# A change to a kernel

A Trainium2 kernel in raw Bass. Each change is traced through the code before it is run; then its result is given, and at the end why.

## The inputs

From the reference program:

~~~python
kernel_name = 'mk_gnn_ffn_d1_gnn_r32_7e50d7'
~~~

The reference program's inputs, by name, type and shape:

~~~text
x: float32 [3125, 256]
src: int32 [50000]
dst: int32 [50000]
L0_gnn_conv_weight: float32 [256, 256]
L0_gnn_conv_bias: float32 [256]
L0_gnn_self_weight: float32 [256, 256]
L0_gnn_bias: float32 [256]
L0_gnn_gamma: float32 [256]
L0_gnn_beta: float32 [256]
L0_ffn_gate_w: float32 [256, 8]
L0_ffn_gate_b: float32 [8]
L0_ffn_w1: float32 [8, 256, 1024]
L0_ffn_b1: float32 [8, 1024]
L0_ffn_w2: float32 [8, 1024, 256]
L0_ffn_b2: float32 [8, 256]
~~~

## The kernel

This version passes the check below. Parts that the changes do not touch are left out, as marked.

~~~python
from contextlib import ExitStack
from math import ceil
import concourse.bass as bass
from concourse import mybir
ALU = mybir.AluOpType
ACT = mybir.ActivationFunctionType
AX_X = mybir.AxisListType.X
F32 = mybir.dt.float32
F32R = mybir.dt.float32r
BF16 = mybir.dt.bfloat16
I32 = mybir.dt.int32
NT = 25
TB = 3
# ... lines 14 to 17 left out
AB = 4
HB = 4
EPS = 1e-5
ROUND = 12582912.0
PACK = 4096
NOWHERE = 1.0e6
FLT_MAX = 3.4028234663852886e38
CAPACITY_FACTOR = 1.25
INFINITE = 1.0e4
LG = 4
CREDIT = 3
T_BANKS = (5, 6, 7)
COUNTS = {14: 0, 20: 1}
# ... lines 31 to 36 stand in the diff
    E = src.shape[0]
    NX, _, F = w1.shape
    NP = N // NT
    NCH = E // NP
    KD = D // 128
    KF = F // 128
    CAP = max(1, ceil(CAPACITY_FACTOR * N / NX))
    SLOTS = 512
    SP4 = ceil(CAP / 4)
    SC = 4 * SP4
    TOK, PRB, RES = D, D + 1, D + 4
    ROW = RES + D
    GRP = 100
    ROWE = E // GRP
    BLK = 250
    NB = ROWE // BLK
    HALVES = ((0, KD * F), (KD * F, KD * F + KF * D))
# ... lines 54 to 57 left out
    CHUNKS = N // CN
# ... lines 59 to 62 left out
    MIDW = CN // 2
    TOP = PACK - 1
    SEGS = ceil(CPT / SEG)
# ... lines 66 to 71 stand in the diff
        return "pool" if t // TX >= 1 and t % TX >= 2 else "act"
    def h2_count(who, tiles):
        return sum(owner(t) == who for t in range(tiles))
    assert NT * NP == N and NCH * NP == E and SC <= SLOTS and NX % 2 == 0 and LN2 % 2 == 0
    assert CHUNKS * CN == N and CPT * CN == NP and CG * NP == CHUNKS and NB * BLK == ROWE and GRP * ROWE == E
    assert N < PACK - 1 and (N + CN) * PACK < 2 ** 24 and CG <= 6 and CN < WIDE - 1
    table = nc.dram_tensor("message_table", (N, D), F32).ap()
    keys = nc.dram_tensor("edge_keys", (E,), F32).ap()
    slots = nc.dram_tensor("dispatched_rows", (NX * SLOTS, ROW), F32).ap()
    with ExitStack() as ctx:
        def sb(name, shape, dt=F32):
            return ctx.enter_context(nc.sbuf_tensor(name, shape, dt))
        def sem(name):
            return ctx.enter_context(nc.semaphore(name))
# ... lines 86 to 96 left out
            def place(self, name, shape, dt=F32):
                size = 2 if dt == BF16 else 4
                for n in shape[1:]:
                    size *= n
                t = nc.alloc_sbuf_tensor_at(name, shape, dt, offset=self.at)
                self.at += ceil(size / 32) * 32
                assert self.at <= self.end, name
                return t
        XY = Part("xy", "xy").place("XY", [NP, NT, ROW])
        Y = XY[:, :, 0:D]
        X = XY[:, :, RES:ROW]
        Z = Part("z", "z").place("Z", [NP, NT, D])
        YS = Part("y", "y").place("YS", [NP, NT, 2, D], F32R)
        p = Part("a", "a")
        A = [p.place(f"A{b}", [NP, NT, NP], F32R) for b in range(2)]
        p = Part("oh", "oh")
        OHR = [p.place(f"OHR{b}", [128, CPT, LN2], BF16) for b in range(2)]
# ... lines 114 to 116 left out
        edges = p.place("edges", [GRP, 2, ROWE], I32)
# ... lines 118 to 128 left out
        kr_bf = p.place("kr_bf", [NP, CG, SPAN], BF16)
        kv_bf = p.place("kv_bf", [NP, CG, SPAN], BF16)
# ... lines 131 to 136 stand in the diff
        wcs_lo = p.place("wcs_lo", [128, KD, 2 * D], F32R)
        h = p.place("h", [NP, HB, D])
# ... lines 139 to 141 left out
        fx_i = p.place("fx_i", [NP, 2, NCH], I32)
# ... lines 143 to 148 left out
        fx_idx = p.place("fx_idx", [NP, 1], I32)
        fx_loc = p.place("fx_loc", [NP, NT])
        p = Part("a", "oh")
        hid_hi = p.place("hid_hi", [128, KF, SC], F32R)
        hid_lo = p.place("hid_lo", [128, KF, SC], F32R)
        buf_hi = p.place("buf_hi", [128, KD, SC], F32R)
        buf_lo = p.place("buf_lo", [128, KD, SC], F32R)
        fin_b = p.place("fin_b", [SP4, 4 * D])
# ... lines 157 to 162 left out
        raw = p.place("raw", [128, KD * F + KF * D])
        w_hi, w_lo = [], []
        px = Part("xy", "xy")
# ... lines 166 to 172 stand in the diff
        R = p.place("R", [SP4, 2, 4, D])
        tail = p.place("tail", [SP4, 2, 4, ROW - D])
        yb = p.place("yb", [SP4, 2, 4, D])
        def w1_of(a):
            return a[:, 0:KD * F].rearrange("p (k f) -> p k f", k=KD)
        def w2_of(a):
            return a[:, KD * F:].rearrange("p (k d) -> p k d", k=KF)
        empty = sb("empty", [SP4, 1, ROW])
        ident = sb("ident", [128, 128])
# ... lines 182 to 195 left out
        wg = sb("wg", [128, KD, NX])
        rows = sb("rows", [NP, 4, D])
# ... lines 198 to 203 stand in the diff
        rT2 = sb("rT2", [128, CHUNKS, 2], BF16)
        vT2 = sb("vT2", [128, CHUNKS, 2], BF16)
        found = sb("found", [NP, 1])
        flag = sb("flag", [1, 1], I32)
# ... lines 208 to 216 left out
        hT = sb("hT", [128, TB, KD, NP])
        dev = sb("dev", [NP, 2, 2, D])
# ... lines 219 to 225 stand in the diff
        H_BANKS, W_BANKS = (0, 1), (2, 3)
        V_BANK, W_BANK, R_BANK, G_BANK = 4, 5, 6, 7
        P_BANKS = (4, 5)
        W_AT, RV_AT, DEG_AT, Y_AT = 4, 7, 12, 15
        ROOTS = {2: 2, 7: 3, 12: 4}
        consts, ident_ready, search_consts = (sem(s) for s in ("consts", "ident_ready", "search_consts"))
        x_ld = [sem(f"x_ld{g}") for g in range(XG)]
        dst_ld, src_ld, wcs_ld, rows_ld, gate_ld, b1_ld, b2_ld = (
            sem(s) for s in ("dst_ld", "src_ld", "wcs_ld", "rows_ld", "gate_ld", "b1_ld", "b2_ld"))
        passed = sem("passed")
        pool_step = sem("pool_step")
        dve_step = sem("dve_step")
        past_ready, in_ready, dst_r_ready, blocks_summed, first_ready = (
            sem(s) for s in ("past_ready", "in_ready", "dst_r_ready", "blocks_summed", "first_ready"))
        key_ready, keys_stored, spans_gathered = (sem(s) for s in ("key_ready", "keys_stored", "spans_gathered"))
# ... lines 241 to 260 left out
        fx_staged, fx_located, fx_gathered, fx_onehot, fx_mm, fx_added, fx_acc = (
            sem(s) for s in ("fx_staged", "fx_located", "fx_gathered", "fx_onehot", "fx_mm", "fx_added", "fx_acc"))
        bn_scale, bnstd, bn_rows, bn_part, x2_ready = (
            sem(s) for s in ("bn_scale", "bnstd", "bn_rows", "bn_part", "x2_ready"))
        out_init = sem("out_init")
        var2_ready, std2_ready, nmr2_ready, h2_turned, h2T_ready = (
            sem(s) for s in ("var2_ready", "std2_ready", "nmr2_ready", "h2_turned", "h2T_ready"))
        h2_ready = {who: sem(f"h2_ready_{who}") for who in ("act", "pool", "dve")}
        logits_done, logits_copied, logits_turned = (
            sem(s) for s in ("logits_done", "logits_copied", "logits_turned"))
        shifted, exped, picked, counted, slots_ready, probs_ready, scattered = (
            sem(s) for s in ("shifted", "exped", "picked", "counted", "slots_ready", "probs_ready", "scattered"))
        raw_ld = [sem(f"raw_ld{half}") for half in range(2)]
        w_hi_ready, w_lo_ready = sem("w_hi_ready"), sem("w_lo_ready")
        r_ld = [sem(f"r_ld{b}") for b in range(2)]
        tail_ld = [sem(f"tail_ld{b}") for b in range(2)]
# ... lines 277 to 285 stand in the diff
        def hold(eng, s, n):
            eng.wait_ge(s, n)
            eng.sem_inc(passed, 1)
        def past(n):
            return n + CREDIT
        def flat(a):
            return a.rearrange("p a d -> p (a d)")
        def seg_chunks(s):
# ... lines 294 to 299 stand in the diff
        def _(sp):
            for c, (v, ready) in enumerate(((dst, dst_ld), (src, src_ld))):
                sp.dma_start(edges[:, c], v.rearrange("(p n) -> p n", p=GRP)).then_inc(ready, 16)
            xt = x.rearrange("(t p) d -> p t d", p=NP)
            def load_x(g):
                for a, z in split(NP, NSPLIT):
                    sp.dma_start(X[a:z, g * TX:(g + 1) * TX, :], xt[a:z, g * TX:(g + 1) * TX, :]).then_inc(x_ld[g], 16)
            for g in range(2):
                load_x(g)
            sp.wait_ge(key_ready, 1)
            sp.dma_start(keys.rearrange("(p n) -> p n", p=GRP), key[:]).then_inc(keys_stored, 16)
            for g in range(2, XG):
                load_x(g)
            for c, v in enumerate((conv_b, self_b, gamma, beta)):
                sp.dma_start(rows[:, c], v.rearrange("(a d) -> a d", a=1).to_broadcast([NP, D])).then_inc(rows_ld, 16)
# ... lines 315 to 320 stand in the diff
                rows_of = slots[e * SLOTS:e * SLOTS + SC, :].rearrange("(p j) c -> p j c", j=4)
                for a, z in split(SP4, SSPLIT):
                    sp.dma_start(rows_of[a:z], empty[a:z].to_broadcast([z - a, 4, ROW])).then_inc(empties_stored, 16)
            def weights(e, first=False):
                sources = (w1[one(e)].rearrange("a (k p) f -> p (a k) f", p=128),
                           w2[one(e)].rearrange("a (k p) d -> p (a k) d", p=128))
                for half, (place, source) in enumerate(zip((w1_of(raw), w2_of(raw)), sources)):
                    if not first:
                        sp.wait_ge(w_hi_ready, 2 * e - 1 + half)
                        sp.wait_ge(w_lo_ready, 2 * e - 1 + half)
                    sp.dma_start(place, source).then_inc(raw_ld[half], 16)
            def load_rows(e, b):
                rows_of = slots[bass.ds(e * SLOTS, SC), 0:D].rearrange("(p j) c -> p j c", j=4)
                for a, z in split(SP4, SSPLIT):
                    sp.dma_start(R[a:z, b], rows_of[a:z]).then_inc(r_ld[b], 16)
            def load_tail(e, b):
                rows_of = slots[bass.ds(e * SLOTS, SC), D:ROW].rearrange("(p j) c -> p j c", j=4)
                for a, z in split(SP4, SSPLIT):
                    sp.dma_start(tail[a:z, b], rows_of[a:z]).then_inc(tail_ld[b], 16)
            sp.wait_ge(sums_done, 1)
            weights(0, True)
            ot = out.rearrange("(t p) d -> p t d", p=NP)
            for g in range(XG):
                sp.wait_ge(x2_ready, g + 1)
                for a, z in split(NP, NSPLIT):
                    sp.dma_start(ot[a:z, g * TX:(g + 1) * TX, :],
                                 X[a:z, g * TX:(g + 1) * TX, :]).then_inc(out_init, 16)
            weights(1)
            sp.wait_ge(scattered, 16 * NT)
            for b in range(2):
                load_rows(b, b)
# ... lines 352 to 378 stand in the diff
        def _(pool):
            pool.iota(baserow[:], [[CN, CHUNKS]], base=0, channel_multiplier=0,
# ... lines 381 to 385 left out
            pool.memset(ident[:], 0.0).then_inc(pool_step, 1)
# ... lines 387 to 389 left out
            pool.memset(ones[:], 1.0).then_inc(consts, 1)
            pool.memset(eps[:], EPS).then_inc(consts, 1)
            pool.wait_ge(pool_step, 4)
            pool.affine_select(out=ident[:], in_=ident[:], compare_op=ALU.not_equal, fill=1.0, base=0,
# ... lines 394 to 396 left out
            pool.affine_select(out=upper[:], in_=upper[:], compare_op=ALU.is_ge, fill=0.0, base=0,
                               pattern=[[1, NP]], channel_multiplier=-1).then_inc(consts, 1)
            pool.iota(lane_r[:], [[1, LN2]], base=-MIDR, channel_multiplier=0,
                      allow_small_or_imprecise_dtypes=True).then_inc(consts, 1)
            pool.memset(lane_v[:], 0.0).then_inc(pool_step, 1)
            pool.wait_ge(pool_step, 5)
            pool.iota(lane_v[:, 0:NP], [[WIDE * PACK, NT], [PACK, CN]], base=-MIDW * PACK, channel_multiplier=0,
                      allow_small_or_imprecise_dtypes=True).then_inc(consts, 1)
            pool.iota(lane[:], [[1, NP]], base=0, channel_multiplier=0,
                      allow_small_or_imprecise_dtypes=True).then_inc(consts, 1)
            pool.iota(tile0[:], [[NP, NT]], base=0, channel_multiplier=0,
                      allow_small_or_imprecise_dtypes=True).then_inc(consts, 1)
            pool.iota(tokid[:], [[NP, NT]], base=0, channel_multiplier=1,
                      allow_small_or_imprecise_dtypes=True).then_inc(consts, 1)
# ... lines 411 to 416 stand in the diff
                if t >= HB:
                    pool.wait_ge(h_turned, t - HB + 1)
                pool.tensor_scalar(h[:, t % HB], X[:, t, :], mv[:, t, 0:1], rstd[:, t:t + 1],
                                   ALU.subtract, ALU.mult).then_inc(h_ready, 1)
            pool.wait_ge(first_ready, 1)
            pool.wait_ge(keys_stored, 16)
            for g in range(CG):
                pool.indirect_dma_start(
                    out=kg[:, g, :], out_offset=None, in_=keys.rearrange("(a n) -> a n", a=1),
                    in_offset=bass.IndirectOffsetOnAxis(ap=first_i[:, g:g + 1], axis=1)).then_inc(spans_gathered, 16)
# ... lines 427 to 454 left out
            with pool.If(late > 0):
# ... lines 456 to 461 left out
                with pool.Fori(0, NCH) as c:
                    hold(pool, fx_staged, c + 1)
                    pool.indirect_dma_start(
                        out=fx_G[:], out_offset=None, in_=table,
                        in_offset=bass.IndirectOffsetOnAxis(ap=fx_idx[:, 0:1], axis=0)).then_inc(fx_gathered, 16)
# ... lines 467 to 474 left out
            for t in range(NT):
                if owner(t) == "pool":
                    pool.wait_ge(nmr2_ready, t // TX + 1)
                    pool.tensor_scalar(Y[:, t, :], X[:, t, :], rstd[:, t:t + 1], nmr[:, t:t + 1],
                                       ALU.mult, ALU.add).then_inc(h2_ready["pool"], 1)
            for n, (t0, t1) in enumerate(ROUTES):
# ... lines 481 to 485 left out
                for t in range(t0, t1):
                    if t == 0:
                        pool.wait_ge(empties_stored, 32 * NX)
                    pool.indirect_dma_start(
# ... lines 490 to 516 stand in the diff
                act.dma_start(wcs[:, k, 0:D], conv_w[k * 128:(k + 1) * 128, :]).then_inc(wcs_ld, 16)
                act.dma_start(wcs[:, k, D:2 * D], self_w[k * 128:(k + 1) * 128, :]).then_inc(wcs_ld, 16)
            act.wait_ge(search_consts, NSEARCH)
# ... lines 520 to 522 left out
            act.activation(wcs_hi[:], wcs[:], ACT.Copy).then_inc(wcs_hi_ready, 1)
            act.wait_ge(consts, NCONST)
# ... lines 525 to 528 left out
            def layernorm(t):
                if t >= HB:
                    act.wait_ge(h_turned, t - HB + 1)
                act.activation(h[:, t % HB], X[:, t, :], ACT.Identity, bias=nmr[:, t:t + 1],
                               scale=rstd[:, t:t + 1]).then_inc(h_ready, 1)
# ... lines 534 to 555 left out
            for t in range(NT):
# ... lines 557 to 561 left out
                if t == W_AT + 1:
                    act.wait_ge(w_turned, 1)
                    act.activation(wT[:, 0:4 * NP], PS[:, W_BANK, 0:4 * NP], ACT.Copy)
                    act.activation(wT[:, 4 * NP:], PS[:, G_BANK, 0:NP], ACT.Copy).then_inc(wT_ready, 1)
                if t == RV_AT + 1:
                    act.wait_ge(rv_turned, 1)
                    pairs(rT2[:, 0:4 * NP], R_BANK, 0, 4 * NP)
                    pairs(rT2[:, 4 * NP:], G_BANK, NP, NP).then_inc(rT_ready, 1)
# ... lines 570 to 575 stand in the diff
                if t >= Y_AT:
                    if scaled == 0:
# ... lines 578 to 598 left out
            for t in range(NT):
# ... lines 600 to 602 left out
                if t == 1:
                    act.wait_ge(b1_turned, 1)
                    act.activation(b1c[:], PS[:, R_BANK, 0:NX * KF], ACT.Copy).then_inc(b1_ready, 1)
# ... lines 606 to 609 left out
            act.wait_ge(flag_ready, 1)
            late = act.value_load(flag[0:1, 0:1], min_val=0, max_val=E)
# ... lines 612 to 621 stand in the diff
            def copy_h2T(t):
                act.wait_ge(h2_turned, t + 1)
                if t >= TB:
                    act.wait_ge(logits_done, t - TB + 1)
                act.activation(hT[:, t % TB], PS[:, T_BANKS[t % TB], 0:KD * NP].rearrange("p (k n) -> p k n", k=KD),
                               ACT.Copy).then_inc(h2T_ready, 1)
# ... lines 628 to 645 left out
            for g in range(XG):
# ... lines 647 to 653 left out
                    act.wait_ge(nmr2_ready, g + 1)
                for t in range(g * TX, (g + 1) * TX):
# ... lines 656 to 662 stand in the diff
                copy_logits(q)
            exp_part(len(ROUTES) - 1)
            act.wait_ge(b1_ready, 1)
            def high_rows(e):
                act.wait_ge(r_turned, e + 1)
                act.activation(buf_hi[:], PS[:, 0:KD, 0:SC], ACT.Copy).then_inc(buf_hi_ready, 1)
# ... lines 669 to 695 stand in the diff
                for j in range(NB):
                    pe.matmul(PS[0:NP, G_BANK, g:g + 1], past_b[:, j, g * NP:(g + 1) * NP], ones_bf[0:GRP, 0:1],
# ... lines 698 to 700 left out
            for g in range(CG):
                for j in range(NB):
                    mm = pe.matmul(PS[0:NP, V_BANK + g // 2, g % 2 * BLK:(g % 2 + 1) * BLK],
                                   in_b[:, j, g * NP:(g + 1) * NP], dst_r[:, j * BLK:(j + 1) * BLK],
                                   start=(j == 0), stop=(j == NB - 1))
            mm.then_inc(blocks_summed, 1)
            pe.wait_ge(ident_ready, 2)
            idn = ident[0:NP, 0:NP]
            def turn_h(t):
# ... lines 710 to 712 left out
                for c in range(KD):
                    mm = pe.transpose(PS[:, H_BANKS[t % 2], c * NP:(c + 1) * NP], h[:, t % HB, c * 128:(c + 1) * 128], idn)
                mm.then_inc(h_turned, 1)
            def times_w(t):
# ... lines 717 to 724 left out
                for c in range(KD):
                    mm = pe.matmul(o, hT_lo[:, t % 2, c], wcs_hi[:, c], start=False, stop=(c == KD - 1))
# ... lines 727 to 733 left out
            for t in range(NT):
# ... lines 735 to 746 left out
                if t == DEG_AT:
                    pe.wait_ge(ohw_ready, 1)
                    for n in range(NT):
                        mm = pe.matmul(PS[0:NP, W_BANK, n:n + 1],
# ... lines 751 to 753 left out
            def build(t, s):
# ... lines 755 to 761 left out
                for i, c in enumerate(seg_chunks(s)):
                    mm = pe.matmul(PS[0:NP, n % AB, i * NP:(i + 1) * NP], OHR[t % 2][:, c, 0:NP],
                                   OHV[t % 2][:, c, 0:NP], start=True, stop=True)
                mm.then_inc(a_built, 1)
            def aggregate(t):
                order = [q for q in range(NT) if q != t] + [t]
                o = PS[0:NP, P_BANKS[t % 2], 0:2 * D]
                for i, q in enumerate(order):
# ... lines 770 to 779 left out
                    mm = pe.matmul(o, A[t % 2][:, q, :], YS[:, q].rearrange("p c d -> p (c d)"), start=(i == 0),
# ... lines 781 to 807 left out
            for c in range(2):
                mm = pe.matmul(PS[0:NP, 2 + c, 0:D], ones[:], acc[:, c], start=True, stop=True)
            mm.then_inc(sums_done, 1)
            pe.wait_ge(gate_ld, 32)
            def turn_h2(t):
# ... lines 813 to 815 left out
                for k in range(KD):
                    mm = pe.transpose(PS[:, T_BANKS[t % TB], k * NP:(k + 1) * NP], Y[:, t, k * 128:(k + 1) * 128], idn)
                mm.then_inc(h2_turned, 1)
            def logits(t):
# ... lines 820 to 823 left out
                for k in range(KD):
                    mm = pe.matmul(PS[0:NX, E_BANKS[q % 2], n * NP:(n + 1) * NP], wg[:, k], hT[:, t % TB, k],
                                   start=(k == 0), stop=(k == KD - 1))
                mm.then_inc(logits_done, 1)
            def turn_logits(q):
                pe.wait_ge(logits_copied, q + 1)
                for t in range(LG * q, min(NT, LG * (q + 1))):
                    bank = next(b for b, (_, t1) in zip(L_BANKS, ROUTES) if t < t1)
                    mm = pe.transpose(PS[0:NP, bank, t * NX:(t + 1) * NX],
                                      lgT[:, q % 2, (t % LG) * NP:(t % LG + 1) * NP], ident[0:NX, 0:NX])
                mm.then_inc(logits_turned, 1)
            def count_tokens(n):
# ... lines 836 to 839 left out
                for t in range(t1 - 1):
                    a = max(t + 1, t0)
                    mm = pe.matmul(counts[:, a:t1], ones_bf[0:NP], pick[:, t].unsqueeze(1).to_broadcast([NP, t1 - a, NX]),
                                   start=False, stop=(t == t1 - 2), skip_group_check=True)
                mm.then_inc(counted, 1)
            for t in range(NT):
                turn_h2(t)
                if t >= TB - 1:
                    done = t - TB + 1
                    logits(done)
                    if done % LG == 1 and done >= LG:
                        turn_logits(done // LG - 1)
# ... lines 852 to 854 left out
                logits(t)
# ... lines 856 to 877 stand in the diff
                        pe.matmul(PS[:, 2 + f % 2, 0:SC], h[:, k, cols], buf_lo[:, k], start=False, stop=False)
# ... lines 879 to 911 stand in the diff
            def link(ins):
# ... lines 913 to 921 stand in the diff
                link(ins)
                for t in range(g * TX, (g + 1) * TX):
                    ins = dve.bn_aggr(mv[:, t], stats[:, t])
                ins.then_inc(ready, 1)
# ... lines 926 to 944 left out
            for j in range(NB):
                ins = dve.tensor_scalar(past_b[:, j], baserow[:], ends[:, j, 1:2], None, ALU.is_gt)
            ins.then_inc(past_ready, 1)
            dve.wait_ge(past_ready, 1)
            for j in range(NB):
                ins = dve.scalar_tensor_tensor(out=in_b[:, j], in0=baserow[:], scalar=ends[:, j, 0:1], in1=past_b[:, j],
# ... lines 951 to 957 left out
            for g in range(CG):
                ins = dve.tensor_scalar(less[:, g], PS[0:NP, V_BANK + g // 2, g % 2 * BLK:(g % 2 + 1) * BLK],
# ... lines 960 to 1001 left out
            for w in range(CN):
                ins = dve.tensor_scalar(OHW[:, :, w], wT[:], float((w - MIDW) * PACK), None, ALU.is_equal)
                if w == CN - 1:
                    ins.then_inc(ohw_ready, 1)
# ... lines 1006 to 1014 left out
            dve.tensor_scalar(rstd1[:], rstd[:], 1.0, None, ALU.add).then_inc(nmr_ready, 1)
            dve.wait_ge(degsqrt, 1)
# ... lines 1017 to 1022 stand in the diff
                if t >= 2:
                    dve.wait_ge(a_built, SEGS * (t - 1))
                for half in range(2):
                    ins = onehot_half(t, half)
                ins.then_inc(onehots, 1)
            def onehot_half(t, half):
                oh, numbers, lanes = ((OHR, rT2, lane_r), (OHV, vT2, lane_v))[half]
                return dve.tensor_tensor(
                    oh[t % 2][:].rearrange("e c (l u) -> e c l u", u=2),
                    numbers[:, t * CPT:(t + 1) * CPT, :].unsqueeze(2).to_broadcast([128, CPT, LN2 // 2, 2]),
                    lanes[:].rearrange("e (l u) -> e l u", u=2).unsqueeze(1).to_broadcast([128, CPT, LN2 // 2, 2]),
# ... lines 1034 to 1093 left out
            with dve.If(late > 0):
# ... lines 1095 to 1121 left out
                for t in range(NT):
                    ins = dve.scalar_tensor_tensor(out=Z[:, t, :], in0=Y[:, t, :], scalar=dinv[:, t:t + 1],
# ... lines 1124 to 1163 left out
            def scale_and_shift(g):
                piece = Y[:, g * TX:(g + 1) * TX, :]
                link(dve.tensor_tensor(piece, piece, bnr[:, 2].unsqueeze(1).to_broadcast([NP, TX, D]), ALU.mult))
                link(dve.tensor_tensor(piece, piece, bnr[:, 3].unsqueeze(1).to_broadcast([NP, TX, D]), ALU.add))
            scale_and_shift(0)
            for g in range(XG):
# ... lines 1170 to 1172 left out
                dve.scalar_tensor_tensor(out=X[:, a:z, :], in0=Y[:, a:z, :], scalar=0.0, in1=X[:, a:z, :],
                                         op0=ALU.max, op1=ALU.add).then_inc(x2_ready, 1)
                dve.wait_ge(x2_ready, g + 1)
                layer_stats(g, var2_ready)
                if g >= 1:
                    layer_norms(g - 1)
# ... lines 1179 to 1184 stand in the diff
                def wide(a):
                    return a.unsqueeze(2).to_broadcast([NP, t1 - t0, NX])
# ... lines 1187 to 1190 left out
                dve.tensor_tensor(t8a[:, t0:t1], logit, wide(best), ALU.subtract).then_inc(shifted, 1)
# ... lines 1192 to 1195 left out
            def place(n):
                t0, t1 = ROUTES[n]
                chosen, place, lost = (v25[:, c, t0:t1] for c in range(1, 4))
                work, picks = lg[:, t0:t1], pick[:, t0:t1]
                dve.wait_ge(picked, n + 1)
                dve.wait_ge(counted, n + 1)
                link(dve.tensor_tensor(work, counts[:, t0:t1], picks, ALU.mult))
                link(dve.tensor_reduce(place, work, AX_X, ALU.add))
                dve.tensor_scalar(lost, place, float(CAP), NOWHERE, ALU.is_gt, ALU.mult)
                link(dve.scalar_tensor_tensor(out=place, in0=chosen, scalar=-float(SLOTS), in1=place,
                                              op0=ALU.mult, op1=ALU.add))
                dve.scalar_tensor_tensor(out=slot_i[:, t0:t1], in0=place, scalar=float(NX * SLOTS - 1), in1=lost,
                                         op0=ALU.add, op1=ALU.add).then_inc(slots_ready, 1)
            def probabilities(n):
                t0, t1 = ROUTES[n]
                dve.wait_ge(exped, n + 1)
                link(dve.tensor_reduce(v25[:, 4, t0:t1], t8b[:, t0:t1], AX_X, ALU.add))
                dve.reciprocal(XY[:, t0:t1, PRB], v25[:, 4, t0:t1]).then_inc(probs_ready, 1)
# ... lines 1214 to 1217 left out
            for t in range(NT):
                if owner(t) == "dve":
# ... lines 1220 to 1229 stand in the diff
                probabilities(n)
            def low_rows(e):
# ... lines 1232 to 1293 stand in the diff
def kernel(**inputs):
    import numpy as np
# ... lines 1296 to 1299 left out
    for name in INPUTS:
        a = np.ascontiguousarray(inputs[name])
# ... lines 1302 to 1308 left out
~~~

## The check

Each version is built for the chip and then run in the instruction-level simulator with its race detector on. The run must end, and the outputs must be finite and agree with the reference within bounds. A version can fail by a data race, a semaphore race, a deadlock, NaN or inf, wrong values, a read of memory that it has not written, or a refusal by the build. The simulator fills memory that was never written with NaN and refuses most reads of bytes that still belong to an earlier tile. The race detector takes semaphore waits and drains, with what follows from them, as order. Queue order serves between TensorE's matmuls and transposes, except in the row-tile case below; on another engine it does not order a compute instruction's write after an earlier compute instruction's read, whatever the distance. It also counts as data races, when nothing orders them, two engines on one PSUM bank and 32-partition quadrant, reads included; two matmuls from different row tiles of one tiling mode into one bank and quadrant; and two Pool instructions in which different Q7 cores both read or both write the same 16 partitions, the cores being counted from each operand's start partition. A wait on an engine's compute instruction covers its earlier compute instructions. Most reads of SBUF or PSUM bytes last written under another tensor's name are refused, padding included.

## Change 1, to the kernel above

~~~diff
--- before.py
+++ after.py
@@ -31,6 +31,7 @@
 EXPS = {15: 0, 21: 1}
 E_BANKS = (4, 1)
 L_BANKS = (2, 3, 2)
+LAST_BANKS = (0, 1, 6, 7)
 def gnn_then_moe(nc, x, src, dst, conv_w, conv_b, self_w, self_b, gamma, beta,
                  gate_w, gate_b, w1, b1, w2, b2, out):
     N, D = x.shape
@@ -66,6 +67,7 @@
     LN2 = NP + 1
     SPREAD = 3
     NSPLIT, SSPLIT = 112, 112
+    LO_AT = 32
     def owner(t):
         if t // TX == XG - 1:
             return "dve"
@@ -131,6 +133,7 @@
         kw_bf = p.place("kw_bf", [NP, CG, SPAN], BF16)
         wT = p.place("wT", [128, CHUNKS], BF16)
         OHW = p.place("OHW", [128, CHUNKS, CN], BF16)
+        b2raw = p.place("b2raw", [LO_AT + NX, D])
         p = Part("a", "a")
         wcs = p.place("wcs", [128, KD, 2 * D])
         wcs_hi = p.place("wcs_hi", [128, KD, 2 * D], F32R)
@@ -166,7 +169,7 @@
         for b, q in enumerate((p, px)):
             w_hi.append(q.place(f"w_hi{b}", [128, KD * F + KF * D], F32R))
             w_lo.append(q.place(f"w_lo{b}", [128, KD * F + KF * D], F32R))
-        b2row = px.place("b2row", [SP4, NX, D])
+        v25 = p.place("v25", [NP, 5, NT])
         hid = px.place("hid", [128, 2, SC])
         fin_a = px.place("fin_a", [SP4, 4 * D])
         p = Part("z", "z")
@@ -198,6 +201,8 @@
         gb = sb("gb", [NX, 1])
         b1r = sb("b1r", [NX * KF, 128])
         b1c = sb("b1c", [128, NX * KF])
+        b2x = sb("b2x", [LO_AT + NX, D], F32R)
+        pick_b2 = sb("pick_b2", [LO_AT + NX, NX], F32R)
         within = sb("within", [NP, CG])
         first = sb("first", [NP, CG])
         first_i = sb("first_i", [NP, CG], I32)
@@ -219,7 +224,6 @@
         acc = sb("acc", [NP, 2, D])
         shift = sb("shift", [NP, D])
         bnr = sb("bnr", [NP, 4, D])
-        v25 = sb("v25", [NP, 5, NT])
         slot_i = sb("slot_i", [NP, NT], I32)
         tok_i = sb("tok_i", [SP4, 2, 4], I32)
         PS = ctx.enter_context(nc.psum_tensor("PS", [128, 8, 512], F32))
@@ -277,9 +281,11 @@
         r_turned, buf_hi_ready, buf_lo_ready, hid_done, hid_relu, hid_hi_ready, hid_lo_ready = (
             sem(s) for s in ("r_turned", "buf_hi_ready", "buf_lo_ready", "hid_done", "hid_relu", "hid_hi_ready",
                              "hid_lo_ready"))
-        ffn_done, y_copied, y_ready, yb_free = (sem(s) for s in ("ffn_done", "y_copied", "y_ready", "yb_free"))
+        ffn_done, y_copied, y_ready, finish_step = (
+            sem(s) for s in ("ffn_done", "y_copied", "y_ready", "finish_step"))
+        b2_zeroed, b2_hi_ready, b2_ready = sem("b2_zeroed"), sem("b2_hi_ready"), sem("b2_ready")
         placed = [sem(f"placed{b}") for b in range(2)]
-        NCONST, NSEARCH = 10, 4
+        NCONST, NSEARCH = 11, 4
         block = ctx.enter_context(nc.Block())
         def one(n):
             return bass.ds(n, 1)
@@ -294,6 +300,10 @@
             return range(s * SEG, min(CPT, (s + 1) * SEG))
         def split(count, at):
             return ((0, at), (at, count))
+        def result(e, j):
+            if e == NX - 1:
+                return PS[0:SP4, LAST_BANKS[j], 0:D]
+            return PS[0:SP4, 4 + 2 * (e % 2) + j // 2, j % 2 * D:(j % 2 + 1) * D]
         seg_before = {SPREAD * s: s for s in range(SEGS)}
         assert max(seg_before) < NT
         @block.sync
@@ -315,6 +325,9 @@
             sp.dma_start(wg[:], gate_w.rearrange("(k p) e -> p k e", p=128)).then_inc(gate_ld, 16)
             sp.dma_start(gb[:], gate_b.rearrange("(e a) -> e a", a=1)).then_inc(gate_ld, 16)
             sp.dma_start(b1r[:], b1.rearrange("e (f p) -> (e f) p", p=128)).then_inc(b1_ld, 16)
+            sp.wait_ge(b2_zeroed, 1)
+            for a in (0, LO_AT):
+                sp.dma_start(b2raw[a:a + NX], b2).then_inc(b2_ld, 16)
             sp.wait_ge(consts, NCONST)
             sp.wait_ge(y_hi_ready, NT)
             for e in range(NX):
@@ -352,27 +365,12 @@
             for b in range(2):
                 load_tail(b, b)
             sp.wait_ge(out_init, 32 * XG)
-            for a, z in split(SP4, SSPLIT):
-                sp.dma_start(b2row[a:z], b2.rearrange("(a e) d -> a e d", a=1)
-                             .to_broadcast([z - a, NX, D])).then_inc(b2_ld, 16)
-            def inputs(e, b):
+            for e in range(2, NX):
                 sp.wait_ge(r_turned, e - 1)
-                load_rows(e, b)
+                load_rows(e, e % 2)
                 weights(e)
-            def tokens(e, i, b):
-                sp.wait_ge(y_ready, e - 1)
-                load_tail(e, b)
-                sp.wait_ge(placed[b], 64 * i)
-                sp.sem_inc(yb_free, 1)
-            inputs(2, 0)
-            with sp.Fori(1, NX // 2 - 1) as i:
-                inputs(2 * i + 1, 1)
-                tokens(2 * i, i, 0)
-                inputs(2 * i + 2, 0)
-                tokens(2 * i + 1, i, 1)
-            inputs(NX - 1, 1)
-            for b in range(2):
-                tokens(NX - 2 + b, NX // 2 - 1, b)
+                sp.wait_ge(y_ready, 4 * (e - 1))
+                load_tail(e, e % 2)
             for b in range(2):
                 sp.wait_ge(placed[b], 16 * 4 * (NX // 2))
         @block.gpsimd
@@ -411,6 +409,10 @@
             pool.iota(rank[:], [[0, NT], [-1, NX]], base=NX, channel_multiplier=0,
                       allow_small_or_imprecise_dtypes=True).then_inc(consts, 1)
             pool.memset(empty[:, :, TOK], NOWHERE).then_inc(consts, 1)
+            pool.memset(b2raw[:], 0.0).then_inc(b2_zeroed, 1)
+            pool.wait_ge(ident_ready, 1)
+            pool.tensor_tensor(pick_b2[:], ident[0:LO_AT + NX, 0:NX], ident[0:LO_AT + NX, LO_AT:LO_AT + NX],
+                               ALU.add).then_inc(consts, 1)
             def layernorm(t):
                 if t % TX == 0:
                     pool.wait_ge(rstd_ready, t // TX + 1)
@@ -490,27 +492,14 @@
                         out=slots, out_offset=bass.IndirectOffsetOnAxis(ap=slot_i[:, t:t + 1], axis=0),
                         in_=XY[:, t, :], in_offset=None,
                         bounds_check=NX * SLOTS - 1, oob_is_err=False).then_inc(scattered, 16)
-            pool.wait_ge(scattered, 16 * NT)
             pool.wait_ge(out_init, 32 * XG)
-            def low_parts(e, b):
-                for half, (a, z) in enumerate(HALVES):
-                    hold(pool, w_hi_ready, 2 * e + half + 1)
-                    pool.tensor_tensor(w_lo[b][:, a:z], raw[:, a:z], w_hi[b][:, a:z].bitcast(F32),
-                                       ALU.subtract).then_inc(w_lo_ready, 1)
-            def place_rows(e, b):
-                hold(pool, y_ready, e + 1)
+            for e in range(NX):
                 for j in range(4):
+                    pool.wait_ge(y_ready, 4 * e + j + 1)
                     pool.indirect_dma_start(
-                        out=out, out_offset=bass.IndirectOffsetOnAxis(ap=tok_i[:, b, j:j + 1], axis=0),
-                        in_=yb[:, b, j, :], in_offset=None,
-                        bounds_check=N - 1, oob_is_err=False).then_inc(placed[b], 16)
-            low_parts(1, 1)
-            with pool.Fori(1, NX // 2) as i:
-                for b in range(2):
-                    low_parts(2 * i + b, b)
-                    place_rows(2 * i - 2 + b, b)
-            place_rows(NX - 2, 0)
-            place_rows(NX - 1, 1)
+                        out=out, out_offset=bass.IndirectOffsetOnAxis(ap=tok_i[:, e % 2, j:j + 1], axis=0),
+                        in_=yb[:, e % 2, j, :], in_offset=None,
+                        bounds_check=N - 1, oob_is_err=False).then_inc(placed[e % 2], 16)
         @block.scalar
         def _(act):
             for k in range(KD):
@@ -570,6 +559,9 @@
                 if t == RV_AT + 2:
                     pairs(vT2[:, 0:4 * NP], V_BANK, 0, 4 * NP)
                     pairs(vT2[:, 4 * NP:], G_BANK, 2 * NP, NP).then_inc(vT_ready, 1)
+                if t == W_AT + 2:
+                    act.wait_ge(b2_ld, 32)
+                    act.activation(b2x[:], b2raw[:], ACT.Copy).then_inc(b2_hi_ready, 1)
                 if t == DEG_AT:
                     act.wait_ge(deg_counted, 1)
                     act.activation(sqdeg[:], PS[0:NP, W_BANK, 0:NT], ACT.Sqrt, bias=ones[:, 0:1]).then_inc(degsqrt, 1)
@@ -612,10 +604,12 @@
             with act.If(late > 0):
                 act.wait_ge(fx_deg, NCH)
                 act.activation(std[:], sqdeg2[:], ACT.Sqrt, bias=ones[:, 0:1]).then_inc(fx_sq, 1)
-            def high_parts(e, b):
-                for half, (a, z) in enumerate(HALVES):
-                    act.wait_ge(raw_ld[half], 16 * (e + 1))
-                    act.activation(w_hi[b][:, a:z], raw[:, a:z], ACT.Copy).then_inc(w_hi_ready, 1)
+            def high_part(e, half):
+                a, z = HALVES[half]
+                act.wait_ge(raw_ld[half], 16 * (e + 1))
+                if e >= 2:
+                    act.wait_ge(ffn_done, 4 * (e - 1))
+                act.activation(w_hi[e % 2][:, a:z], raw[:, a:z], ACT.Copy).then_inc(w_hi_ready, 1)
             act.wait_ge(bn_scale, 1)
             act.activation(bnr[:, 1], bnr[:, 0], ACT.Sqrt, bias=eps[0:NP, 0:1]).then_inc(bnstd, 1)
             act.wait_ge(gate_ld, 32)
@@ -656,7 +650,8 @@
                     if owner(t) == "act":
                         act.activation(Y[:, t, :], X[:, t, :], ACT.Identity, bias=nmr[:, t:t + 1],
                                        scale=rstd[:, t:t + 1]).then_inc(h2_ready["act"], 1)
-            high_parts(0, 0)
+            for half in range(2):
+                high_part(0, half)
             for t in range((XG - 1) * TX, NT):
                 copy_tile(t)
             for q in range(NQ - 2, NQ):
@@ -669,27 +664,42 @@
             def hidden(e):
                 for f in range(KF):
                     act.wait_ge(hid_done, KF * e + f + 1)
-                    act.wait_ge(hid_lo_ready, past(KF * e + f - 1) if f >= 2 else past(KF * e))
+                    if KF * e + f >= 2:
+                        act.wait_ge(hid_lo_ready, KF * e + f - 1)
                     act.activation(hid[:, f % 2], PS[:, 2 + f % 2, 0:SC], ACT.Relu,
                                    bias=b1c[:, one(KF * e + f)]).then_inc(hid_relu, 1)
                     act.wait_ge(hid_relu, KF * e + f + 1)
-                    act.wait_ge(ffn_done, past(e))
+                    if e >= 1:
+                        act.wait_ge(ffn_done, 4 * e)
                     act.activation(hid_hi[:, f], hid[:, f % 2], ACT.Copy).then_inc(hid_hi_ready, 1)
+            def take_result(e, j):
+                act.activation(yb[:, e % 2, j], result(e, j), ACT.Copy,
+                               scale=tail[:, e % 2, j, PRB - D:PRB - D + 1]).then_inc(y_copied, 1)
+            def ready_to_take(e):
+                act.wait_ge(tail_ld[e % 2], 32 * (e // 2 + 1))
+                if e >= 2:
+                    act.wait_ge(placed[e % 2], 64 * (e // 2))
             high_rows(0)
             act.wait_ge(scattered, 16 * NT)
             act.wait_ge(out_init, 32 * XG)
-            hidden(0)
-            high_parts(1, 1)
-            high_rows(1)
-            with act.Fori(1, NX // 2) as i:
-                for b in range(2):
-                    hidden(2 * i - 1 + b)
-                    high_rows(2 * i + b)
-                    high_parts(2 * i + b, b)
-            hidden(NX - 1)
+            for e in range(NX):
+                hidden(e)
+                if e + 1 < NX:
+                    high_rows(e + 1)
+                    high_part(e + 1, 0)
+                if e >= 1:
+                    ready_to_take(e - 1)
+                    act.wait_ge(ffn_done, 4 * e)
+                    for j in range(4):
+                        take_result(e - 1, j)
+                if e + 1 < NX:
+                    high_part(e + 1, 1)
+            ready_to_take(NX - 1)
+            for j in range(4):
+                act.wait_ge(ffn_done, 4 * (NX - 1) + j + 1)
+                take_result(NX - 1, j)
         @block.tensor
         def _(pe):
-            pe.sem_inc(ffn_done, CREDIT)
             pe.wait_ge(search_consts, NSEARCH)
             pe.wait_ge(past_ready, 1)
             for g in range(CG):
@@ -856,22 +866,22 @@
             for q in range(NQ - 2, NQ):
                 turn_logits(q)
             count_tokens(len(ROUTES) - 1)
-            def turn_rows(e, i, b):
-                pe.wait_ge(r_ld[b], 32 * (i + 1))
+            def turn_rows(e):
+                pe.wait_ge(r_ld[e % 2], 32 * (e // 2 + 1))
                 for j in range(4):
                     for k in range(KD):
-                        mm = pe.transpose(PS[:, k, j * SP4:(j + 1) * SP4], R[:, b, j, k * 128:(k + 1) * 128],
+                        mm = pe.transpose(PS[:, k, j * SP4:(j + 1) * SP4], R[:, e % 2, j, k * 128:(k + 1) * 128],
                                           ident[0:SP4, 0:SP4])
                 mm.then_inc(r_turned, 1)
-            def hidden(e, b):
+            def hidden(e):
                 pe.wait_ge(buf_hi_ready, e + 1)
                 pe.wait_ge(buf_lo_ready, e + 1)
                 pe.wait_ge(w_hi_ready, 2 * e + 1)
                 pe.wait_ge(w_lo_ready, 2 * e + 1)
-                h, l = w1_of(w_hi[b]), w1_of(w_lo[b])
+                h, l = w1_of(w_hi[e % 2]), w1_of(w_lo[e % 2])
                 for f in range(KF):
                     cols = slice(f * 128, (f + 1) * 128)
-                    if f >= 2:
+                    if KF * e + f >= 2:
                         pe.wait_ge(hid_relu, KF * e + f - 1)
                     for k in range(KD):
                         pe.matmul(PS[:, 2 + f % 2, 0:SC], h[:, k, cols], buf_hi[:, k], start=(k == 0), stop=False)
@@ -879,33 +889,43 @@
                         mm = pe.matmul(PS[:, 2 + f % 2, 0:SC], l[:, k, cols], buf_hi[:, k],
                                        start=False, stop=(k == KD - 1))
                     mm.then_inc(hid_done, 1)
-            def results(e, b):
+            def bias_row(e, j):
+                pe.matmul(result(e, j), pick_b2[:, e:e + 1].to_broadcast([LO_AT + NX, SP4]), b2x[:],
+                          start=(e == NX - 1 or j % 2 == 0), stop=False, skip_group_check=True)
+            def add_hidden(e, j, f):
+                cols = slice(j * SP4, (j + 1) * SP4)
+                h, l = w2_of(w_hi[e % 2]), w2_of(w_lo[e % 2])
+                o = result(e, j)
+                pe.matmul(o, hid_hi[:, f, cols], h[:, f], start=False, stop=False, skip_group_check=True)
+                pe.matmul(o, hid_hi[:, f, cols], l[:, f], start=False, stop=False, skip_group_check=True)
+                return pe.matmul(o, hid_lo[:, f, cols], h[:, f], start=False, stop=(f == KF - 1), skip_group_check=True)
+            def results_ready(e):
                 pe.wait_ge(w_hi_ready, 2 * e + 2)
                 pe.wait_ge(w_lo_ready, 2 * e + 2)
-                pe.wait_ge(y_copied, past(4 * e))
-                h, l = w2_of(w_hi[b]), w2_of(w_lo[b])
+                if e >= 2:
+                    pe.wait_ge(y_copied, 4 * (e - 1))
+            pe.wait_ge(b2_ready, 1)
+            turn_rows(0)
+            for e in range(NX - 1):
+                hidden(e)
+                turn_rows(e + 1)
+                results_ready(e)
+                for j in range(4):
+                    bias_row(e, j)
                 for f in range(KF):
-                    pe.wait_ge(hid_lo_ready, past(KF * e + f + 1))
+                    pe.wait_ge(hid_lo_ready, KF * e + f + 1)
                     for j in range(4):
-                        cols = slice(j * SP4, (j + 1) * SP4)
-                        o = PS[0:SP4, 4 + j, 0:D]
-                        pe.matmul(o, hid_hi[:, f, cols], h[:, f], start=(f == 0), stop=False)
-                        pe.matmul(o, hid_hi[:, f, cols], l[:, f], start=False, stop=False)
-                        mm = pe.matmul(o, hid_lo[:, f, cols], h[:, f], start=False, stop=(f == KF - 1))
+                        mm = add_hidden(e, j, f)
+                mm.then_inc(ffn_done, 4)
+            e = NX - 1
+            hidden(e)
+            results_ready(e)
+            for j in range(4):
+                bias_row(e, j)
+                for f in range(KF):
+                    pe.wait_ge(hid_lo_ready, KF * e + f + 1)
+                    mm = add_hidden(e, j, f)
                 mm.then_inc(ffn_done, 1)
-            turn_rows(0, 0, 0)
-            hidden(0, 0)
-            turn_rows(1, 0, 1)
-            results(0, 0)
-            with pe.Fori(1, NX // 2) as i:
-                hidden(2 * i - 1, 1)
-                turn_rows(2 * i, i, 0)
-                results(2 * i - 1, 1)
-                hidden(2 * i, 0)
-                turn_rows(2 * i + 1, i, 1)
-                results(2 * i, 0)
-            hidden(NX - 1, 1)
-            results(NX - 1, 1)
         @block.vector
         def _(dve):
             done = [0]
@@ -913,9 +933,6 @@
                 done[0] += 1
                 ins.then_inc(dve_step, 1)
                 dve.wait_ge(dve_step, done[0])
-            for s in (y_copied, hid_lo_ready):
-                dve.sem_inc(s, CREDIT)
-            dve.sem_inc(yb_free, 2)
             def layer_stats(g, ready):
                 for t in range(g * TX, (g + 1) * TX):
                     ins = dve.bn_stats(stats[:, t], X[:, t, :])
@@ -1017,6 +1034,8 @@
             dve.reciprocal(dinv[:], sqdeg[:]).then_inc(dinv_ready, 1)
             dve.tensor_reduce(found[:], PS[0:NP, W_BANK, 0:NT], AX_X, ALU.add).then_inc(found_ready, 1)
             low_hT(14)
+            dve.wait_ge(b2_hi_ready, 1)
+            dve.tensor_tensor(b2x[LO_AT:], b2raw[LO_AT:], b2x[LO_AT:].bitcast(F32), ALU.subtract).then_inc(b2_ready, 1)
             dve.wait_ge(rows_ld, 64)
             dve.tensor_tensor(bnr[:, 0], rows[:, 0], rows[:, 1], ALU.add).then_inc(bias_ready, 1)
             def onehot_tile(t):
@@ -1179,6 +1198,11 @@
                 if g == 1:
                     scale_and_shift(XG - 1)
             counts = PS[0:NP, 0, 0:NT * NX].rearrange("p (t e) -> p t e", e=NX)
+            def low_part(e, half):
+                a, z = HALVES[half]
+                dve.wait_ge(w_hi_ready, 2 * e + half + 1)
+                dve.tensor_tensor(w_lo[e % 2][:, a:z], raw[:, a:z], w_hi[e % 2][:, a:z].bitcast(F32),
+                                  ALU.subtract).then_inc(w_lo_ready, 1)
             def choose(n):
                 t0, t1 = ROUTES[n]
                 best, chosen = v25[:, 0, t0:t1], v25[:, 1, t0:t1]
@@ -1220,10 +1244,8 @@
                     dve.tensor_scalar(Y[:, t, :], X[:, t, :], rstd[:, t:t + 1], nmr[:, t:t + 1],
                                       ALU.mult, ALU.add).then_inc(h2_ready["dve"], 1)
             probabilities(0)
-            for half, (a, z) in enumerate(HALVES):
-                dve.wait_ge(w_hi_ready, half + 1)
-                dve.tensor_tensor(w_lo[0][:, a:z], raw[:, a:z], w_hi[0][:, a:z].bitcast(F32),
-                                  ALU.subtract).then_inc(w_lo_ready, 1)
+            for half in range(2):
+                low_part(0, half)
             for n in range(1, len(ROUTES)):
                 choose(n)
                 place(n)
@@ -1232,62 +1254,47 @@
                 dve.wait_ge(buf_hi_ready, e + 1)
                 dve.tensor_tensor(buf_lo[:], PS[:, 0:KD, 0:SC], buf_hi[:].bitcast(F32),
                                   ALU.subtract).then_inc(buf_lo_ready, 1)
-            def low_hidden(e):
+            def low_hidden(e, f):
+                dve.wait_ge(hid_hi_ready, KF * e + f + 1)
+                dve.tensor_tensor(hid_lo[:, f], hid[:, f % 2], hid_hi[:, f].bitcast(F32),
+                                  ALU.subtract).then_inc(hid_lo_ready, 1)
+            finished = [0]
+            def then(ins):
+                finished[0] += 1
+                ins.then_inc(finish_step, 1)
+                dve.wait_ge(finish_step, finished[0])
+            def tokens(e):
+                dve.wait_ge(tail_ld[e % 2], 32 * (e // 2 + 1))
+                if e >= 2:
+                    dve.wait_ge(placed[e % 2], 64 * (e // 2))
+                then(dve.tensor_copy(tok_i[:, e % 2], tail[:, e % 2, :, TOK - D]))
+            def finish(e, j0, j1):
+                dve.wait_ge(y_copied, 4 * e + j1)
+                y = yb[:, e % 2, j0:j1].rearrange("p j d -> p (j d)")
+                fa, fb = fin_a[:, j0 * D:j1 * D], fin_b[:, j0 * D:j1 * D]
+                then(dve.tensor_scalar(fa, y, FLT_MAX, None, ALU.is_le))
+                then(dve.scalar_tensor_tensor(out=fb, in0=y, scalar=-FLT_MAX, in1=fa, op0=ALU.is_ge, op1=ALU.subtract))
+                then(dve.tensor_scalar(fb, fb, INFINITE, None, ALU.mult))
+                then(dve.scalar_tensor_tensor(out=fa.bitcast(I32), in0=y, scalar=-FLT_MAX, in1=fa,
+                                              op0=ALU.is_ge, op1=ALU.mult))
+                then(dve.copy_predicated(fb, fa.bitcast(I32), y))
+                dve.tensor_tensor(yb[:, e % 2, j0:j1], fb.rearrange("p (j d) -> p j d", d=D),
+                                  tail[:, e % 2, j0:j1, RES - D:ROW - D], ALU.add).then_inc(y_ready, j1 - j0)
+            low_rows(0)
+            for e in range(NX):
                 for f in range(KF):
-                    dve.wait_ge(hid_hi_ready, KF * e + f + 1)
-                    dve.tensor_tensor(hid_lo[:, f], hid[:, f % 2], hid_hi[:, f].bitcast(F32),
-                                      ALU.subtract).then_inc(hid_lo_ready, 1)
-            before, LINKS = done[0], 7
-            def take_results(e, b):
-                dve.wait_ge(ffn_done, past(e + 1))
-                dve.wait_ge(yb_free, e + 1)
-                for j in range(4):
-                    dve.tensor_tensor(yb[:, b, j], PS[0:SP4, 4 + j, 0:D], flat(b2row[:, one(e), :]),
-                                      ALU.add).then_inc(y_copied, 1)
-            def finish(e, i, b):
-                n = 0
-                def then(ins):
-                    nonlocal n
-                    n += 1
-                    ins.then_inc(dve_step, 1)
-                    hold(dve, dve_step, LINKS * e + (before + n))
-                hold(dve, tail_ld[b], 32 * (i + 1))
-                dve.tensor_copy(tok_i[:, b], tail[:, b, :, TOK - D])
-                dve.wait_ge(y_copied, past(4 * e + 4))
-                for j in range(4):
-                    ins = dve.tensor_scalar(yb[:, b, j], yb[:, b, j], tail[:, b, j, PRB - D:PRB - D + 1], None,
-                                            ALU.mult)
-                then(ins)
-                y = yb[:, b].rearrange("p j d -> p (j d)")
-                then(dve.tensor_scalar(fin_a[:], y, FLT_MAX, None, ALU.is_le))
-                then(dve.scalar_tensor_tensor(out=fin_b[:], in0=y, scalar=-FLT_MAX, in1=fin_a[:],
-                                              op0=ALU.is_ge, op1=ALU.subtract))
-                then(dve.tensor_scalar(fin_b[:], fin_b[:], INFINITE, None, ALU.mult))
-                then(dve.scalar_tensor_tensor(out=fin_a[:].bitcast(I32), in0=y, scalar=-FLT_MAX, in1=fin_a[:],
-                                              op0=ALU.is_ge, op1=ALU.mult))
-                then(dve.copy_predicated(fin_b[:], fin_a[:].bitcast(I32), y))
-                then(dve.tensor_tensor(yb[:, b], fin_b[:].rearrange("p (j d) -> p j d", j=4),
-                                       tail[:, b, :, RES - D:ROW - D], ALU.add))
-                dve.sem_inc(y_ready, 1)
-                assert n == LINKS
-            low_rows(0)
-            low_hidden(0)
-            low_rows(1)
-            dve.wait_ge(b2_ld, 32)
-            with dve.Fori(1, NX // 2) as i:
-                take_results(2 * i - 2, 0)
-                low_hidden(2 * i - 1)
-                low_rows(2 * i)
-                finish(2 * i - 2, i - 1, 0)
-                take_results(2 * i - 1, 1)
-                low_hidden(2 * i)
-                low_rows(2 * i + 1)
-                finish(2 * i - 1, i - 1, 1)
-            take_results(NX - 2, 0)
-            low_hidden(NX - 1)
-            finish(NX - 2, NX // 2 - 1, 0)
-            take_results(NX - 1, 1)
-            finish(NX - 1, NX // 2 - 1, 1)
+                    low_hidden(e, f)
+                    if e >= 1 and f == KF // 2 - 1:
+                        low_part(e, 1)
+                if e + 1 < NX:
+                    low_rows(e + 1)
+                    low_part(e + 1, 0)
+                if e >= 1:
+                    tokens(e - 1)
+                    finish(e - 1, 0, 4)
+            tokens(NX - 1)
+            for j in range(4):
+                finish(NX - 1, j, j + 1)
 INPUTS = ["x", "src", "dst", "L0_gnn_conv_weight", "L0_gnn_conv_bias", "L0_gnn_self_weight", "L0_gnn_bias",
           "L0_gnn_gamma", "L0_gnn_beta", "L0_ffn_gate_w", "L0_ffn_gate_b", "L0_ffn_w1", "L0_ffn_b1",
           "L0_ffn_w2", "L0_ffn_b2"]
~~~

### Trace

1. The hunks in order.
- `LAST_BANKS`, `LO_AT = 32`: constants.
- `b2raw` [LO_AT+NX, D] joins the search part. `v25` moves from its own allocation into `p` behind `w_lo0`. `b2row` goes.
- New `b2x`, `pick_b2` (F32R). Semaphores `finish_step`, `b2_zeroed`, `b2_hi_ready`, `b2_ready` come, `yb_free` goes, NCONST becomes 11.
- `result(e, j)` gives PSUM places: half-banks 4-5 or 6-7, and banks 0, 1, 6, 7 for the last expert.
- SP: two b2 loads behind `b2_zeroed`; the expert loop is unrolled.
- Pool: memset of `b2raw`, `pick_b2`; `low_parts` leaves; `place_rows` waits per j.
- ACT: b2 copy at t == 6; `high_part` by halves; `take_result` evacuates PSUM.
- PE: bias by matmul, `ffn_done` counts 4 per expert.
- DVE: low part of b2, `low_part`, `tokens`, `finish(e, j0, j1)`.

2. Sizes. CHUNKS is 5·NP from `wT[:, 4 * NP:]` and its bank of NP columns, so CG = 5 and CN = 5. NP is odd, divisible by 5 and between 113 and 128, hence 125, with N = 3125. KD = 2 and D = 256 fit `j % 2 * D` in one bank. SSPLIT = 112 and SC ≤ 512 fit NX = 8: CAP = 489, SP4 = 123, SC = 492. KF is taken as 8; the counts below need only that it is even.

3. b2 path. The memset covers all 40 rows of `b2raw`; SP waits `b2_zeroed` 1, then loads rows 0-7 and 32-39, `b2_ld` reaching 32. ACT waits 32 and copies all 40 rows to `b2x`, rounded. DVE waits `b2_hi_ready` and rewrites rows 32-39 as raw minus rounded. All its operands start at partition 32, and `b2x` is wholly written. `pick_b2` is `ident[0:40, 0:8] + ident[0:40, 32:40]`: column e has ones in rows e and 32+e. The matmul adds high and low rows of b2 for all 123 output rows. The values agree.

4. Does PE see `pick_b2` written? Pool adds 1 to `consts`; ACT waits NCONST = 11 before its b2 copy; DVE waits that copy; PE waits `b2_ready`. The chain closes it. Pool waits `ident_ready` 1 before reading `ident`; which instruction gives the first increment is left out. Memory starts at partition 0 in every Pool operand, so each Q7 core stays in its own 16 partitions.

5. Is `b2raw` overwritten before DVE reads it? The part that owns it is left out, as are the writers of YS at `t >= Y_AT`. DVE reads it after `dinv_ready` was incremented, so a writer released only by `dinv_ready` into these bytes would race. OHW, in the same part, is last needed by PE at t = 12. No printed line shows an overlap; this stays a residual risk.

6. `v25`. The name is first written in the printed code by `choose(0)`, after aggregation. Its bytes lie behind raw, `w_hi0` and `w_lo0`, so no weight write meets it. `raw` waits `sums_done`, which follows the last aggregate on PE. The added 500 bytes are guarded by the part's assert.

7. PSUM bits. For e < 7, j = 0 starts bank 4 (or 6), j = 1 has `start=False`. The Trainium skill's PSUM page says a first matmul clears the whole bank in the written quadrants, and a later one without that flag overwrites clear columns. 123 rows touch all four quadrants and the halves are disjoint, so j = 1 overwrites, and the hidden products add. The j order `bias_row` 0, 1, 2, 3 precedes any `add_hidden`. For e = 7 each j has its own bank and start.

8. Bank reuse. `results_ready(e)` waits `y_copied` 4(e-1): at e = 2, 4, so expert 0 has left banks 4-5; at e = 7, 24, so expert 5 has left 6-7, while expert 6 may still sit in 4-5, untouched. Banks 0 and 1 were read by `high_rows(7)` and `low_rows(7)`; `hidden(7)` waits `buf_hi_ready` 8 and `buf_lo_ready` 8. ACT taking j = 0 reads bank 0 while PE writes bank 1. No shared bank remains.

9. First trips for deadlock. ACT e = 0: `hidden(0)`, `high_rows(1)` needs `r_turned` 2, which PE gives after `hidden(0)`. `high_part(1,0)` and `(1,1)` need `raw_ld` 32, whose loads need `w_lo_ready` 1 and 2, done before. PE `results(0)` sets `ffn_done` 4. ACT `hidden(1)` needs 4. DVE at f = 3 does `low_part(1,1)`, needing `w_hi_ready` 4, already issued by ACT. PE `results(1)` needs `w_lo_ready` 4: satisfied. ACT `high_part(2,0)` needs `raw_ld[0]` 48: SP's e = 2 half 0 needs 3 and 3. Half 1 needs 4 and 4. Nothing circles.

10. SP between experts: `load_tail(2)` waits `y_ready` 4, from `finish(0)` at DVE e = 1, which needs `y_copied` 4 from ACT e = 1. ACT's work up to there needs only SP's `weights(2)`, issued earlier. At e = 3 the same pattern shifts: `weights(3)` half 1 needs 6, from DVE `low_part(2,1)` in its e = 2 loop. At the end `placed[b]` reaches 4 experts × 64 = 256, as waited. No cycle.

11. Buffer reuse. `w_hi[0]` for e = 2 waits `ffn_done` 4; `w_lo[0]` follows `w_hi_ready` 5. `hid[:, f % 2]` at count 8e+f waits `hid_lo_ready` 8e+f-1, and that DVE read itself waited the ACT copy, so both readers are finished. `hid_hi` waits `ffn_done` 4e. `buf_hi` follows `r_turned`, later on PE than `hidden(e)`. `w_hi[1]`, `hid` and `fin_a` in the XY bytes follow ACT's waits on `scattered` and `out_init`, so the dropped Pool wait is covered.

12. Does the next `finish` overwrite `fin_b` while the last add reads it? That add increments only `y_ready`. Between them `then(...)` increments `finish_step` on a later DVE instruction and waits; a wait on an instruction covers earlier ones. For e = 7, slices differ too. `yb` and `tok_i` wait `placed` 64·(e//2). `tail` is reloaded only after `y_ready`.

13. Increments of 4 on a matmul and on the last add: the Trainium skill's overview lists compute increments of 1, which leaves a legality doubt; counts themselves work, each semaphore having one producer engine. The last expert adds 1 four times, and ACT waits 29 to 32. The stationary broadcast has step 0, and the Trainium skill names no printed limit it breaks.

14. Arithmetic: (hidden result + b2) is scaled by the probability, as before, now on ACT; `finish` keeps the inf and NaN rewriting.

15. Weighing: the riskiest new accesses are the PSUM half-banks, closed by `pe.wait_ge(y_copied, 4 * (e - 1))` and the start on even j. Residual doubts are the hidden overlay of `b2raw` and space. The forecast is a pass.

Verdict before the run: it passes the check (chance of passing: 77 in 100).

### Result

The version passed the check. It also gave the right result on a Trainium2 chip.

## Why change 1 passed

A near version failed with a data race:

~~~text
PsumBankConflict: PSUM bank conflict (core 0): Activation READ(PS) and the earlier PE WRITE(PS) both use PSUM bank 6, partitions 0-31, and nothing orders them: the earlier instruction is PE instruction #2880 and engine Activation is only synchronized with PE instructions through #2862.
Prior Instruction I-5696 :  PE Matmult out=[dt.float32@PS_set+3328:[[4096, 123], [1, 256]]] in=[dt.float32r@w_lo1_106_set+3328:[[4096, 128], [1, 256]], dt.float32r@hid_hi_92_set+2583:[[3936, 128], [1, 123]]] start_tensor_calc=False stop_tensor_calc=False tile_size=(128, 128) tile_position=(0, 0) 
[cut]
~~~

From that version to this one:

~~~diff
--- before.py
+++ after.py
@@ -32,4 +32,5 @@
 E_BANKS = (4, 1)
 L_BANKS = (2, 3, 2)
+LAST_BANKS = (0, 1, 6, 7)
 def gnn_then_moe(nc, x, src, dst, conv_w, conv_b, self_w, self_b, gamma, beta,
                  gate_w, gate_b, w1, b1, w2, b2, out):
@@ -301,4 +302,6 @@
             return ((0, at), (at, count))
         def result(e, j):
+            if e == NX - 1:
+                return PS[0:SP4, LAST_BANKS[j], 0:D]
             return PS[0:SP4, 4 + 2 * (e % 2) + j // 2, j % 2 * D:(j % 2 + 1) * D]
         seg_before = {SPREAD * s: s for s in range(SEGS)}
@@ -888,5 +891,6 @@
                     mm.then_inc(hid_done, 1)
             def bias_row(e, j):
-                pe.matmul(result(e, j), pick_b2[:, e:e + 1].to_broadcast([LO_AT + NX, SP4]), b2x[:], start=True, stop=False, skip_group_check=True)
+                pe.matmul(result(e, j), pick_b2[:, e:e + 1].to_broadcast([LO_AT + NX, SP4]), b2x[:],
+                          start=(e == NX - 1 or j % 2 == 0), stop=False, skip_group_check=True)
             def add_hidden(e, j, f):
                 cols = slice(j * SP4, (j + 1) * SP4)
~~~

The weakest place is the last expert's evacuation. There ACT takes a result after `act.wait_ge(ffn_done, 4 * (NX - 1) + j + 1)`, while PE still accumulates the next j. What keeps it right is `return PS[0:SP4, LAST_BANKS[j], 0:D]`: one bank per j, so ACT reading bank 0 meets PE in bank 1.

The near version used half-banks for expert 7 too: j = 0 and 1 in bank 6, 2 and 3 in bank 7. In the message, 3328 = 6·512 + 256, the second half of bank 6, so the writer works on j = 1. The `hid_hi` offset 2583 = 5·492 + 123 gives f = 5, j = 1. From PE #2862 to #2880 are 18 instructions: one bias, 15 products of f = 0 to 4, two of f = 5. So #2862 ends j = 0, and the reader is likely `take_result(7, 0)`. The deciding rule, stated by the check and the PSUM skill page, counts bank and quadrant, not columns.

The `start` edit matters too. With `start=True` on odd j, experts before the last would lose the even j's bias, since the clear covers the whole bank (inferred: the near version had this `start`, but its message reports only the race). The last expert's own banks need a start each.

The trace in hindsight. The forecast was right, decided by step 8: "ACT taking j = 0 reads bank 0 while PE writes bank 1"; step 7 gives the accumulation bits correctly. No step's conclusion is false, but two details are. Step 10's "needs only SP's `weights(2)`" leaves out `load_rows(2)`, which ACT's `high_rows(2)` needs through `r_turned` 3; SP issues it before `weights(2)`, so still no cycle arises. Step 6 names `choose(0)` as the first printed write of `v25`, but no printed line of `choose` writes it; the first printed write is in `place`. Step 2's "hence 125" is the right value, but its stated premises also admit 115; the message's 123 agrees with SP4 = 123. Its taken KF = 8 is confirmed by the message: row step 3936 = 8·492. The counts 24, 29 to 32 and 256 recount correctly.

Steps 4 and 5 rested partly on left-out lines (the first `ident_ready` increment, the overlay of `b2raw`). The pass raised no objection to these, to space, to increments of 4 or to the step-0 stationary operand; the chip run also gave the right result.

To carry over. When a change lets one engine evacuate PSUM results one at a time while TensorE still accumulates the next, check that the result being read and the one being accumulated share no bank and quadrant, since disjoint columns of one bank and quadrant still collide. When two groups open at once share a bank and quadrants, check that only the first issued there clears the bits.
